# A change to a kernel

A Trainium2 kernel in Tile for eight cores. Each change is traced through the code before it is run; then its result is given, and at the end why.

## The inputs

From the reference program:

~~~python
kernel_name = 'mk_seq_postln_d1_jaxref_r8_c7cab3'
_drawn_inputs = setup_float32
def setup_float32(seed: int=0):
    np.random.seed(seed)
    _w = jnp.asarray
    def _L0_attn_setup():
        import jax, jax.numpy as jnp
        import numpy as np
        B, S, D = (2, 256, 512)
        NH, NKV = (32, 8)
        HD = D // NH
        N_REP = NH // NKV
        key = jax.random.key(0)
        ks = jax.random.split(key, 5)
        scale = 0.02
        return {'x': jax.random.normal(ks[0], (B, S, D), dtype=jnp.float32), 'wq': jax.random.normal(ks[1], (D, NH * HD), dtype=jnp.float32) * scale, 'wk': jax.random.normal(ks[2], (D, NKV * HD), dtype=jnp.float32) * scale, 'wv': jax.random.normal(ks[3], (D, NKV * HD), dtype=jnp.float32) * scale, 'wo': jax.random.normal(ks[4], (NH * HD, D), dtype=jnp.float32) * scale}
    _L0_attn_in = _L0_attn_setup()
    def _L0_ffn_setup():
        import jax, jax.numpy as jnp
        import numpy as np
        DIM = 512
        INTER = 1792
        SPARSITY = 32
        RANK = 16
        key = jax.random.key(0)
        ks = jax.random.split(key, 5)
        B, T = (32, 1)
        x = jax.random.normal(ks[0], (B, T, DIM), dtype=jnp.float32)
        c1_w = jax.random.normal(ks[1], (RANK, DIM), dtype=jnp.float32) * (1.0 / np.sqrt(DIM))
        c2_w = jax.random.normal(ks[2], (INTER, RANK), dtype=jnp.float32) * (1.0 / np.sqrt(RANK))
        w1 = jax.random.normal(ks[3], (INTER, DIM), dtype=jnp.float32) * (1.0 / np.sqrt(DIM))
        w2t = jax.random.normal(ks[4], (INTER, DIM), dtype=jnp.float32) * (1.0 / np.sqrt(INTER))
        return {'x': x, 'c1_w': c1_w, 'c2_w': c2_w, 'w1': w1, 'w2t': w2t}
    _L0_ffn_in = _L0_ffn_setup()
    _d = {'L0_attn_x': _L0_attn_in['x'], 'L0_attn_wq': _L0_attn_in['wq'], 'L0_attn_wk': _L0_attn_in['wk'], 'L0_attn_wv': _L0_attn_in['wv'], 'L0_attn_wo': _L0_attn_in['wo'], 'L0_ffn_c1_w': _L0_ffn_in['c1_w'], 'L0_ffn_c2_w': _L0_ffn_in['c2_w'], 'L0_ffn_w1': _L0_ffn_in['w1'], 'L0_ffn_w2t': _L0_ffn_in['w2t']}
    _x0 = _d['L0_attn_x']
    _d['L0_attn_x'] = jax.random.normal(jax.random.fold_in(jax.random.key(0), 1), (4, 512, 512), dtype=_x0.dtype)
    del _x0
    return _d
def setup_float32(seed=0):
    import zlib
    import numpy as np
    out = dict(_drawn_inputs(seed))
    spreads = {}
    factors = {'L0_attn_wq': 6.906, 'L0_attn_wk': 6.764, 'L0_attn_wv': 3.314, 'L0_attn_wo': 3.225}
    for name, (base, spread) in spreads.items():
        noise = np.random.default_rng([zlib.crc32(name.encode()), seed]).standard_normal(out[name].shape)
        drawn = base * np.exp(spread * noise) if base else spread * noise
        out[name] = jnp.asarray(drawn.astype(out[name].dtype))
    for name, factor in factors.items():
        out[name] = (out[name] * factor).astype(out[name].dtype)
    return out
def setup_inputs():
    return {k: jnp.asarray(v).astype(jnp.bfloat16) for k, v in setup_float32(0).items()}
~~~

## The kernel

This version passes the check below.

~~~python
import concourse.bass as bass
from concourse import mybir
from concourse.masks import make_identity
BF = mybir.dt.bfloat16
FH = mybir.dt.float16
F32 = mybir.dt.float32
ACT = mybir.ActivationFunctionType
ALU = mybir.AluOpType
AX = mybir.AxisListType
def input_shard_spec():
    return {"L0_attn_x": (("core_a", "core_b"), None, None)}
def kernel(tc, ins, outs):
    nc = tc.nc
    x = ins["L0_attn_x"]
    wq, wk, wv, wo = (ins["L0_attn_w" + c] for c in "qkvo")
    c1, c2, w1, w2 = (ins["L0_ffn_" + c] for c in ("c1_w", "c2_w", "w1", "w2t"))
    out = outs[0]
    pid = nc.partition_id()
    half = pid % 2
    with (
        tc.sbuf_pool(name="const", bufs=1) as const,
        tc.sbuf_pool(name="work", bufs=2) as work,
        tc.psum_pool(name="psum", bufs=2) as psum,
    ):
        x_sb = const.tile([128, 4, 512], BF, name="x_sb")
        for t in range(4):
            nc.sync.dma_start(out=x_sb[:, t, :], in_=x[0, t * 128:(t + 1) * 128, :])
        wk_sb = const.tile([128, 4, 128], BF, name="wk_sb")
        nc.scalar.dma_start(out=wk_sb[:], in_=wk[:, :].rearrange("(t p) n -> p t n", p=128))
        wq_sb = const.tile([128, 4, 512], BF, name="wq_sb")
        nc.scalar.dma_start(out=wq_sb[:], in_=wq[:, :].rearrange("(t p) n -> p t n", p=128))
        wv_sb = const.tile([128, 4, 128], BF, name="wv_sb")
        nc.scalar.dma_start(out=wv_sb[:], in_=wv[:, :].rearrange("(t p) n -> p t n", p=128))
        id_bf = const.tile([128, 128], BF, name="id_bf")
        make_identity(nc, id_bf[:])
        id_fh = const.tile([128, 128], FH, name="id_fh")
        make_identity(nc, id_fh[:])
        par_m = const.tile([128, 2], F32, name="par_m")
        nc.vector.reduce_sum(
            out=par_m[:], in_=id_fh[:].rearrange("p (i par d) -> p par i d", par=2, d=16), axis=AX.XY
        )
        v_aug = const.tile([128, 4, 8, 17], BF, name="v_aug")
        nc.gpsimd.memset(v_aug[:], 1.0)
        x_own = const.tile([128, 2, 512], BF, name="x_own")
        nc.gpsimd.dma_start(
            out=x_own[:],
            in_=x[0, bass.ds(half * 256, 256), :].rearrange("(c p) n -> p c n", p=128),
        )
        wo_sb = const.tile([128, 4, 512], BF, name="wo_sb")
        nc.sync.dma_start(out=wo_sb[:], in_=wo[:, :].rearrange("(t p) n -> p t n", p=128))
        c1_sb = const.tile([32, 512], BF, name="c1_sb")
        c2_sb = const.tile([128, 14, 32], BF, name="c2_sb")
        for j in range(2):
            nc.sync.dma_start(out=c1_sb[16 * j:16 * j + 16, :], in_=c1[:, :])
            nc.sync.dma_start(
                out=c2_sb[:, :, 16 * j:16 * j + 16], in_=c2[:, :].rearrange("(t p) n -> p t n", p=128)
            )
        w1T = const.tile([128, 4, 1792], BF, name="w1T")
        nc.sync.dma_start_transpose(out=w1T[:], in_=w1[:, :])
        w2_sb = const.tile([128, 14, 512], BF, name="w2_sb")
        nc.sync.dma_start(out=w2_sb[:], in_=w2[:, :].rearrange("(t p) n -> p t n", p=128))
        xT = const.tile([128, 4, 512], BF, name="xT")
        for t in range(4):
            pt = psum.tile([128, 4, 128], BF, name="pt", tag="mm")
            for d in range(4):
                nc.tensor.transpose(pt[:, d, :], x_sb[:, t, d * 128:(d + 1) * 128], id_bf[:])
            nc.vector.tensor_copy(out=xT[:, :, t * 128:(t + 1) * 128], in_=pt[:])
        KT = const.tile([128, 2, 512], FH, name="KT")
        pk = psum.tile([128, 512], F32, name="pk", tag="mm")
        for d in range(4):
            nc.tensor.matmul(pk[:], wk_sb[:, d, :], xT[:, d, :], start=d == 0, stop=d == 3)
        for par in range(2):
            nc.vector.tensor_scalar(
                out=KT[:, par, :], in0=pk[:], scalar1=par_m[:, par:par + 1], scalar2=None, op0=ALU.mult
            )
        QT = const.tile([128, 2, 4, 128], FH, name="QT")
        wq_r = const.tile([128, 4, 4, 128], BF, name="wq_r")
        wq_v = wq_sb[:].rearrange("p t (g r d) -> p r t g d", g=8, r=4)
        for r in range(4):
            (nc.vector if r % 2 == 0 else nc.gpsimd).tensor_copy(
                out=wq_r[:, r].rearrange("p t (g d) -> p t g d", g=8), in_=wq_v[:, r]
            )
        for r in range(4):
            pq = psum.tile([128, 2, 128], F32, name="pq", tag="mm")
            for d in range(4):
                nc.tensor.matmul(
                    pq[:].rearrange("p c q -> p (c q)"), wq_r[:, r, d, :], xT[:, d, bass.ds(half * 256, 256)],
                    start=d == 0, stop=d == 3,
                )
            nc.vector.tensor_copy(out=QT[:, :, r, :], in_=pq[:])
        for t in range(4):
            pv = psum.tile([128, 128], F32, name="pv", tag="mm")
            for d in range(4):
                nc.tensor.matmul(pv[:], xT[:, d, t * 128:(t + 1) * 128], wv_sb[:, d, :], start=d == 0, stop=d == 3)
            nc.vector.tensor_copy(out=v_aug[:, t, :, 0:16], in_=pv[:].rearrange("p (g d) -> p g d", g=8))
        c1T = const.tile([128, 4, 32], BF, name="c1T")
        pc = psum.tile([128, 4, 32], BF, name="pc", tag="mm")
        for d in range(4):
            nc.tensor.transpose(pc[:, d, :], c1_sb[:, d * 128:(d + 1) * 128], id_bf[:32, :32])
        nc.vector.tensor_copy(out=c1T[:], in_=pc[:])
        c2T = const.tile([32, 14, 128], BF, name="c2T")
        for hh in range(2):
            pc2 = psum.tile([32, 7, 128], BF, name="pc2", tag="mm")
            for n in range(7):
                nc.tensor.transpose(pc2[:, n, :], c2_sb[:, hh * 7 + n, :], id_bf[:])
            nc.vector.tensor_copy(out=c2T[:, hh * 7:hh * 7 + 7, :], in_=pc2[:])
        c2T_f = c2T[:].rearrange("p n i -> p (n i)")
        lo_m = const.tile([32, 1], F32, name="lo_m")
        nc.vector.tensor_copy(out=lo_m[:], in_=par_m[:32, 1:2])
        fin = const.tile([128, 2, 512], BF, name="fin")
        def layer_norm(dst, src, tag):
            st = work.tile([128, 6], F32, name="st", tag="st")
            nc.vector.bn_stats(out=st[:], in_=src)
            mv = work.tile([128, 2], F32, name="mv", tag="mv")
            nc.vector.bn_aggr(out=mv[:], in_=st[:])
            rs = work.tile([128, 1], F32, name="rs", tag="rs")
            nc.vector.tensor_scalar(out=rs[:], in0=mv[:, 1:2], scalar1=1e-5, scalar2=None, op0=ALU.add)
            nc.scalar.activation(rs[:], rs[:], ACT.Ln)
            nc.scalar.activation(rs[:], rs[:], ACT.Exp, scale=-0.5)
            nc.vector.tensor_scalar(
                out=dst, in0=src, scalar1=mv[:, 0:1], scalar2=rs[:], op0=ALU.subtract, op1=ALU.mult
            )
        def attention(c):
            On = work.tile([128, 4, 2, 4, 16], BF, name="On", tag="On")
            for par in range(2):
                po = psum.tile([128, 4, 4, 17], F32, name="po", tag="po", bufs=1)
                for kt in range(4):
                    for ib in range(2):
                        sc = psum.tile([128, 2, 512], F32, name="sc", tag="sc")
                        for j in range(2):
                            i = ib * 2 + j
                            nc.tensor.matmul(
                                sc[:, j, :],
                                KT[32 * i:32 * i + 32, par, kt * 128:(kt + 1) * 128],
                                QT[32 * i:32 * i + 32, c].rearrange("p r q -> p (r q)"),
                                start=True, stop=True,
                            )
                        P = work.tile([128, 2, 4, 128], BF, name="P", tag="P", bufs=4)
                        nc.scalar.activation(
                            P[:].rearrange("p j r q -> p (j r q)"), sc[:].rearrange("p j n -> p (j n)"),
                            ACT.Exp, scale=0.25,
                        )
                        for j in range(2):
                            i = ib * 2 + j
                            for r in range(4):
                                nc.tensor.matmul(
                                    po[:, i, r, :], P[:, j, r, :], v_aug[:, kt, 2 * i + par, :],
                                    start=(kt == 0 and i == 0 and r == 0),
                                    stop=(kt == 3 and i == 3 and r == 3),
                                    skip_group_check=True,
                                )
                rl = work.tile([128, 4, 4, 1], F32, name="rl", tag="rl")
                nc.vector.reciprocal(out=rl[:], in_=po[:, :, :, 16:17])
                nc.vector.tensor_tensor(
                    out=On[:, :, par], in0=po[:, :, :, 0:16], in1=rl[:].to_broadcast([128, 4, 4, 16]), op=ALU.mult
                )
            return On
        def post(c, On):
            Of = On[:].rearrange("p i a r d -> p (i a r d)")
            pot = psum.tile([128, 4, 128], BF, name="pot", tag="mm")
            for m in range(4):
                nc.tensor.transpose(pot[:, m, :], Of[:, m * 128:(m + 1) * 128], id_bf[:])
            OT = work.tile([128, 4, 128], BF, name="OT", tag="OT")
            nc.vector.tensor_copy(out=OT[:], in_=pot[:])
            pw = psum.tile([128, 512], F32, name="pw", tag="mm")
            for m in range(4):
                nc.tensor.matmul(pw[:], OT[:, m, :], wo_sb[:, m, :], start=m == 0, stop=m == 3)
            y = work.tile([128, 512], F32, name="y", tag="y")
            nc.vector.tensor_tensor(out=y[:], in0=pw[:], in1=x_own[:, c, :], op=ALU.add)
            x1 = work.tile([128, 512], FH, name="x1", tag="x1")
            layer_norm(x1[:], y[:], "a")
            pxt = psum.tile([128, 4, 128], FH, name="pxt", tag="mm")
            for d in range(4):
                nc.tensor.transpose(pxt[:, d, :], x1[:, d * 128:(d + 1) * 128], id_fh[:])
            x1T = work.tile([128, 4, 128], FH, name="x1T", tag="x1T")
            nc.vector.tensor_copy(out=x1T[:], in_=pxt[:])
            ptt = psum.tile([32, 128], F32, name="ptt", tag="mm")
            for d in range(4):
                nc.tensor.matmul(ptt[:], c1T[:, d, :], x1T[:, d, :], start=d == 0, stop=d == 3)
            thi = work.tile([32, 128], BF, name="thi", tag="thi")
            nc.vector.tensor_copy(out=thi[:], in_=ptt[:])
            nc.vector.tensor_scalar(out=thi[:], in0=thi[:], scalar1=lo_m[:], scalar2=None, op0=ALU.mult)
            tt = work.tile([32, 128], BF, name="tt", tag="tt")
            nc.vector.tensor_tensor(out=tt[:], in0=ptt[:], in1=thi[:], op=ALU.subtract)
            hm = work.tile([128, 1792], BF, name="hm", tag="hm")
            for n in range(4):
                sl = slice(n * 448, n * 448 + 448)
                pi = psum.tile([128, 14, 32], F32, name="pi", tag="mm")
                nc.tensor.matmul(pi[:].rearrange("p b s -> p (b s)"), tt[:], c2T_f[:, sl], start=True, stop=True)
                mx = work.tile([128, 14, 1], F32, name="mx", tag="mx")
                nc.vector.reduce_max(out=mx[:], in_=pi[:], axis=AX.X)
                mk = work.tile([128, 14, 32], BF, name="mk", tag="mk")
                nc.vector.tensor_tensor(out=mk[:], in0=pi[:], in1=mx[:].to_broadcast([128, 14, 32]), op=ALU.is_equal)
                ph = psum.tile([128, 448], F32, name="ph", tag="mm")
                for d in range(4):
                    nc.tensor.matmul(ph[:], x1T[:, d, :], w1T[:, d, sl], start=d == 0, stop=d == 3)
                nc.vector.scalar_tensor_tensor(
                    out=hm[:, sl], in0=ph[:], scalar=0.0, in1=mk[:].rearrange("p b s -> p (b s)"),
                    op0=ALU.max, op1=ALU.mult,
                )
            hT = work.tile([128, 14, 128], BF, name="hT", tag="hT")
            for a, b in ((0, 4), (4, 8), (8, 12), (12, 14)):
                pht = psum.tile([128, 4, 128], BF, name="pht", tag="mm")
                for n in range(a, b):
                    nc.tensor.transpose(pht[:, n - a, :], hm[:, n * 128:(n + 1) * 128], id_bf[:])
                nc.vector.tensor_copy(out=hT[:, a:b, :], in_=pht[:, 0:b - a, :])
            pf = psum.tile([128, 512], F32, name="pf", tag="mm")
            for n in range(14):
                nc.tensor.matmul(pf[:], hT[:, n, :], w2_sb[:, n, :], start=n == 0, stop=n == 13)
            z = work.tile([128, 512], F32, name="z", tag="y")
            nc.vector.tensor_tensor(out=z[:], in0=pf[:], in1=x1[:], op=ALU.add)
            layer_norm(fin[:, c, :], z[:], "b")
        On0 = attention(0)
        post(0, On0)
        On1 = attention(1)
        post(1, On1)
        every = const.tile([128, 8, 1024], BF, name="every")
        with tc.collective(replica_groups=[list(range(8))], shared_outs=[every[:]], sems=1) as cc:
            (recv,) = cc.sems
            cc.remote_dma_broadcast_einops(
                every[:], fin[:].rearrange("p c n -> p (c n)"), remote_sem=recv, repeat="R p f -> S p R f"
            )
            cc.wait_inc(recv, 16, acquire=[every[:]])
        flat = out[:, :, :].flatten_outer_dims().rearrange("(r c p) n -> p r c n", r=8, c=2)
        for r in range(8):
            nc.sync.dma_start(out=flat[:, r], in_=every[:, r, :].rearrange("p (c n) -> p c n", c=2))
~~~

## The check

Each version is built for the chip and then run in the instruction-level simulator with its race detector on. The run must end, and the outputs must be finite and agree with the reference within bounds. A version can fail by a data race, a semaphore race, a deadlock, NaN or inf, wrong values, a read of memory that it has not written, or a refusal by the build. The simulator fills memory that was never written with NaN and refuses most reads of bytes that still belong to an earlier tile. Tile gives a tile its slot at its first write; tiles of one tag take their slots in the order in which the code first writes them, while other ready work may be reordered; a deadlock over slots is found when the kernel is built.

## Change 1, to the kernel above

~~~diff
--- before.py
+++ after.py
@@ -1,5 +1,6 @@
 import concourse.bass as bass
 from concourse import mybir
+from concourse.libnrt import PhysicalAddress, get_dma_mask_from_physical, logical_to_physical_core_id
 from concourse.masks import make_identity
 BF = mybir.dt.bfloat16
 FH = mybir.dt.float16
@@ -7,6 +8,7 @@
 ACT = mybir.ActivationFunctionType
 ALU = mybir.AluOpType
 AX = mybir.AxisListType
+ENG = mybir.EngineType
 def input_shard_spec():
     return {"L0_attn_x": (("core_a", "core_b"), None, None)}
 def kernel(tc, ins, outs):
@@ -17,37 +19,23 @@
     out = outs[0]
     pid = nc.partition_id()
     half = pid % 2
+    nc.scalar.preload_act_table_set("exp_and_others")
     with (
         tc.sbuf_pool(name="const", bufs=1) as const,
         tc.sbuf_pool(name="work", bufs=2) as work,
         tc.psum_pool(name="psum", bufs=2) as psum,
+        tc.manual_schedule(engines={ENG.PE, ENG.Activation, ENG.DVE, ENG.SP}),
     ):
-        x_sb = const.tile([128, 4, 512], BF, name="x_sb")
-        for t in range(4):
-            nc.sync.dma_start(out=x_sb[:, t, :], in_=x[0, t * 128:(t + 1) * 128, :])
+        xT = const.tile([128, 4, 512], BF, name="xT")
+        nc.sync.dma_start_transpose(out=xT[:], in_=x[0])
         wk_sb = const.tile([128, 4, 128], BF, name="wk_sb")
         nc.scalar.dma_start(out=wk_sb[:], in_=wk[:, :].rearrange("(t p) n -> p t n", p=128))
         wq_sb = const.tile([128, 4, 512], BF, name="wq_sb")
         nc.scalar.dma_start(out=wq_sb[:], in_=wq[:, :].rearrange("(t p) n -> p t n", p=128))
         wv_sb = const.tile([128, 4, 128], BF, name="wv_sb")
         nc.scalar.dma_start(out=wv_sb[:], in_=wv[:, :].rearrange("(t p) n -> p t n", p=128))
-        id_bf = const.tile([128, 128], BF, name="id_bf")
-        make_identity(nc, id_bf[:])
-        id_fh = const.tile([128, 128], FH, name="id_fh")
-        make_identity(nc, id_fh[:])
-        par_m = const.tile([128, 2], F32, name="par_m")
-        nc.vector.reduce_sum(
-            out=par_m[:], in_=id_fh[:].rearrange("p (i par d) -> p par i d", par=2, d=16), axis=AX.XY
-        )
-        v_aug = const.tile([128, 4, 8, 17], BF, name="v_aug")
-        nc.gpsimd.memset(v_aug[:], 1.0)
-        x_own = const.tile([128, 2, 512], BF, name="x_own")
-        nc.gpsimd.dma_start(
-            out=x_own[:],
-            in_=x[0, bass.ds(half * 256, 256), :].rearrange("(c p) n -> p c n", p=128),
-        )
-        wo_sb = const.tile([128, 4, 512], BF, name="wo_sb")
-        nc.sync.dma_start(out=wo_sb[:], in_=wo[:, :].rearrange("(t p) n -> p t n", p=128))
+        w1T = const.tile([128, 4, 1792], BF, name="w1T")
+        nc.sync.dma_start_transpose(out=w1T[:], in_=w1[:, :])
         c1_sb = const.tile([32, 512], BF, name="c1_sb")
         c2_sb = const.tile([128, 14, 32], BF, name="c2_sb")
         for j in range(2):
@@ -55,125 +43,134 @@
             nc.sync.dma_start(
                 out=c2_sb[:, :, 16 * j:16 * j + 16], in_=c2[:, :].rearrange("(t p) n -> p t n", p=128)
             )
-        w1T = const.tile([128, 4, 1792], BF, name="w1T")
-        nc.sync.dma_start_transpose(out=w1T[:], in_=w1[:, :])
+        wo_sb = const.tile([128, 4, 512], BF, name="wo_sb")
+        nc.sync.dma_start(out=wo_sb[:], in_=wo[:, :].rearrange("(t p) n -> p t n", p=128))
         w2_sb = const.tile([128, 14, 512], BF, name="w2_sb")
         nc.sync.dma_start(out=w2_sb[:], in_=w2[:, :].rearrange("(t p) n -> p t n", p=128))
-        xT = const.tile([128, 4, 512], BF, name="xT")
-        for t in range(4):
-            pt = psum.tile([128, 4, 128], BF, name="pt", tag="mm")
-            for d in range(4):
-                nc.tensor.transpose(pt[:, d, :], x_sb[:, t, d * 128:(d + 1) * 128], id_bf[:])
-            nc.vector.tensor_copy(out=xT[:, :, t * 128:(t + 1) * 128], in_=pt[:])
-        KT = const.tile([128, 2, 512], FH, name="KT")
-        pk = psum.tile([128, 512], F32, name="pk", tag="mm")
+        x_own = const.tile([128, 2, 512], BF, name="x_own")
+        nc.sync.dma_start(
+            out=x_own[:],
+            in_=x[0, bass.ds(half * 256, 256), :].rearrange("(c p) n -> p c n", p=128),
+        )
+        warm = const.tile([128, 512], BF, name="warm")
+        nc.vector.memset(warm[:], 0.0)
+        nhalf = const.tile([128, 1], F32, name="nhalf")
+        nc.vector.memset(nhalf[:], -0.5)
+        id_bf = const.tile([128, 128], BF, name="id_bf")
+        make_identity(nc, id_bf[:])
+        id_fh = const.tile([128, 128], FH, name="id_fh")
+        make_identity(nc, id_fh[:])
+        v_aug = const.tile([128, 4, 8, 17], BF, name="v_aug")
+        nc.gpsimd.memset(v_aug[:], 1.0)
+        head_m = const.tile([128, 8], F32, name="head_m")
+        nc.vector.reduce_sum(
+            out=head_m[:], in_=id_bf[:].rearrange("p (g d) -> p g d", d=16), axis=AX.X
+        )
+        lo_m = const.tile([32, 1], F32, name="lo_m")
+        nc.vector.tensor_copy(out=lo_m[:], in_=head_m[:32, 1:2])
+        wps = psum.tile([128, 512], F32, name="wps", tag="mm")
+        for _ in range(9):
+            nc.tensor.matmul(wps[:], warm[:, 0:128], warm[:], start=True, stop=True)
+        pk = psum.tile([128, 512], F32, name="pk", tag="S")
         for d in range(4):
             nc.tensor.matmul(pk[:], wk_sb[:, d, :], xT[:, d, :], start=d == 0, stop=d == 3)
-        for par in range(2):
+        KT = const.tile([128, 512], FH, name="KT")
+        nc.vector.tensor_copy(out=KT[:], in_=pk[:])
+        KM = const.tile([128, 8, 512], FH, name="KM")
+        def kmask(g):
             nc.vector.tensor_scalar(
-                out=KT[:, par, :], in0=pk[:], scalar1=par_m[:, par:par + 1], scalar2=None, op0=ALU.mult
-            )
-        QT = const.tile([128, 2, 4, 128], FH, name="QT")
+                out=KM[:, g, :], in0=KT[:], scalar1=head_m[:, g:g + 1], scalar2=None, op0=ALU.mult
+            )
+        kmask(0)
         wq_r = const.tile([128, 4, 4, 128], BF, name="wq_r")
         wq_v = wq_sb[:].rearrange("p t (g r d) -> p r t g d", g=8, r=4)
         for r in range(4):
             (nc.vector if r % 2 == 0 else nc.gpsimd).tensor_copy(
                 out=wq_r[:, r].rearrange("p t (g d) -> p t g d", g=8), in_=wq_v[:, r]
             )
-        for r in range(4):
-            pq = psum.tile([128, 2, 128], F32, name="pq", tag="mm")
-            for d in range(4):
-                nc.tensor.matmul(
-                    pq[:].rearrange("p c q -> p (c q)"), wq_r[:, r, d, :], xT[:, d, bass.ds(half * 256, 256)],
-                    start=d == 0, stop=d == 3,
-                )
-            nc.vector.tensor_copy(out=QT[:, :, r, :], in_=pq[:])
-        for t in range(4):
+        QT = const.tile([128, 2, 4, 128], FH, name="QT")
+        def q_proj(c):
+            pq = psum.tile([128, 4, 128], F32, name="pq", tag="mm")
+            for r in range(4):
+                for d in range(4):
+                    nc.tensor.matmul(
+                        pq[:, r, :], wq_r[:, r, d, :], xT[:, d, bass.ds(half * 256 + c * 128, 128)],
+                        start=(r == 0 and d == 0), stop=(r == 3 and d == 3), skip_group_check=True,
+                    )
+            nc.vector.tensor_copy(out=QT[:, c], in_=pq[:])
+        def v_proj(t):
             pv = psum.tile([128, 128], F32, name="pv", tag="mm")
             for d in range(4):
                 nc.tensor.matmul(pv[:], xT[:, d, t * 128:(t + 1) * 128], wv_sb[:, d, :], start=d == 0, stop=d == 3)
             nc.vector.tensor_copy(out=v_aug[:, t, :, 0:16], in_=pv[:].rearrange("p (g d) -> p g d", g=8))
+        q_proj(0)
+        kmask(1)
         c1T = const.tile([128, 4, 32], BF, name="c1T")
-        pc = psum.tile([128, 4, 32], BF, name="pc", tag="mm")
-        for d in range(4):
-            nc.tensor.transpose(pc[:, d, :], c1_sb[:, d * 128:(d + 1) * 128], id_bf[:32, :32])
-        nc.vector.tensor_copy(out=c1T[:], in_=pc[:])
         c2T = const.tile([32, 14, 128], BF, name="c2T")
-        for hh in range(2):
-            pc2 = psum.tile([32, 7, 128], BF, name="pc2", tag="mm")
-            for n in range(7):
-                nc.tensor.transpose(pc2[:, n, :], c2_sb[:, hh * 7 + n, :], id_bf[:])
-            nc.vector.tensor_copy(out=c2T[:, hh * 7:hh * 7 + 7, :], in_=pc2[:])
         c2T_f = c2T[:].rearrange("p n i -> p (n i)")
-        lo_m = const.tile([32, 1], F32, name="lo_m")
-        nc.vector.tensor_copy(out=lo_m[:], in_=par_m[:32, 1:2])
+        def small_weights():
+            for t in range(1, 4):
+                v_proj(t)
+                yield
+            kmask(2)
+            kmask(3)
+            q_proj(1)
+            yield
+            kmask(4)
+            kmask(5)
+            pc = psum.tile([128, 4, 32], BF, name="pc", tag="mm")
+            for d in range(4):
+                nc.tensor.transpose(pc[:, d, :], c1_sb[:, d * 128:(d + 1) * 128], id_bf[:32, :32])
+            nc.vector.tensor_copy(out=c1T[:], in_=pc[:])
+            yield
+            kmask(6)
+            kmask(7)
+            for hh in range(2):
+                pc2 = psum.tile([32, 7, 128], BF, name="pc2", tag="mm")
+                for n in range(7):
+                    nc.tensor.transpose(pc2[:, n, :], c2_sb[:, hh * 7 + n, :], id_bf[:])
+                    if n == 3:
+                        yield
+                nc.vector.tensor_copy(out=c2T[:, hh * 7:hh * 7 + 7, :], in_=pc2[:])
+                yield
         fin = const.tile([128, 2, 512], BF, name="fin")
-        def layer_norm(dst, src, tag):
+        def layer_norm(dst, src):
             st = work.tile([128, 6], F32, name="st", tag="st")
             nc.vector.bn_stats(out=st[:], in_=src)
             mv = work.tile([128, 2], F32, name="mv", tag="mv")
             nc.vector.bn_aggr(out=mv[:], in_=st[:])
             rs = work.tile([128, 1], F32, name="rs", tag="rs")
-            nc.vector.tensor_scalar(out=rs[:], in0=mv[:, 1:2], scalar1=1e-5, scalar2=None, op0=ALU.add)
-            nc.scalar.activation(rs[:], rs[:], ACT.Ln)
-            nc.scalar.activation(rs[:], rs[:], ACT.Exp, scale=-0.5)
+            nc.gpsimd.tensor_scalar(out=rs[:], in0=mv[:, 1:2], scalar1=1e-5, scalar2=None, op0=ALU.add)
+            nc.gpsimd.tensor_tensor(out=rs[:], in0=rs[:], in1=nhalf[:], op=ALU.pow)
+            yield
             nc.vector.tensor_scalar(
                 out=dst, in0=src, scalar1=mv[:, 0:1], scalar2=rs[:], op0=ALU.subtract, op1=ALU.mult
             )
-        def attention(c):
-            On = work.tile([128, 4, 2, 4, 16], BF, name="On", tag="On")
-            for par in range(2):
-                po = psum.tile([128, 4, 4, 17], F32, name="po", tag="po", bufs=1)
-                for kt in range(4):
-                    for ib in range(2):
-                        sc = psum.tile([128, 2, 512], F32, name="sc", tag="sc")
-                        for j in range(2):
-                            i = ib * 2 + j
-                            nc.tensor.matmul(
-                                sc[:, j, :],
-                                KT[32 * i:32 * i + 32, par, kt * 128:(kt + 1) * 128],
-                                QT[32 * i:32 * i + 32, c].rearrange("p r q -> p (r q)"),
-                                start=True, stop=True,
-                            )
-                        P = work.tile([128, 2, 4, 128], BF, name="P", tag="P", bufs=4)
-                        nc.scalar.activation(
-                            P[:].rearrange("p j r q -> p (j r q)"), sc[:].rearrange("p j n -> p (j n)"),
-                            ACT.Exp, scale=0.25,
-                        )
-                        for j in range(2):
-                            i = ib * 2 + j
-                            for r in range(4):
-                                nc.tensor.matmul(
-                                    po[:, i, r, :], P[:, j, r, :], v_aug[:, kt, 2 * i + par, :],
-                                    start=(kt == 0 and i == 0 and r == 0),
-                                    stop=(kt == 3 and i == 3 and r == 3),
-                                    skip_group_check=True,
-                                )
-                rl = work.tile([128, 4, 4, 1], F32, name="rl", tag="rl")
-                nc.vector.reciprocal(out=rl[:], in_=po[:, :, :, 16:17])
-                nc.vector.tensor_tensor(
-                    out=On[:, :, par], in0=po[:, :, :, 0:16], in1=rl[:].to_broadcast([128, 4, 4, 16]), op=ALU.mult
-                )
-            return On
-        def post(c, On):
-            Of = On[:].rearrange("p i a r d -> p (i a r d)")
+        On = [const.tile([128, 8, 4, 16], BF, name=f"On{c}") for c in range(2)]
+        def post(c, tail):
+            Of = On[c][:].rearrange("p g r d -> p (g r d)")
             pot = psum.tile([128, 4, 128], BF, name="pot", tag="mm")
             for m in range(4):
                 nc.tensor.transpose(pot[:, m, :], Of[:, m * 128:(m + 1) * 128], id_bf[:])
             OT = work.tile([128, 4, 128], BF, name="OT", tag="OT")
             nc.vector.tensor_copy(out=OT[:], in_=pot[:])
+            yield
             pw = psum.tile([128, 512], F32, name="pw", tag="mm")
             for m in range(4):
                 nc.tensor.matmul(pw[:], OT[:, m, :], wo_sb[:, m, :], start=m == 0, stop=m == 3)
+                if m == 1:
+                    yield
             y = work.tile([128, 512], F32, name="y", tag="y")
             nc.vector.tensor_tensor(out=y[:], in0=pw[:], in1=x_own[:, c, :], op=ALU.add)
             x1 = work.tile([128, 512], FH, name="x1", tag="x1")
-            layer_norm(x1[:], y[:], "a")
+            yield from layer_norm(x1[:], y[:])
+            yield
             pxt = psum.tile([128, 4, 128], FH, name="pxt", tag="mm")
             for d in range(4):
                 nc.tensor.transpose(pxt[:, d, :], x1[:, d * 128:(d + 1) * 128], id_fh[:])
             x1T = work.tile([128, 4, 128], FH, name="x1T", tag="x1T")
             nc.vector.tensor_copy(out=x1T[:], in_=pxt[:])
+            yield
             ptt = psum.tile([32, 128], F32, name="ptt", tag="mm")
             for d in range(4):
                 nc.tensor.matmul(ptt[:], c1T[:, d, :], x1T[:, d, :], start=d == 0, stop=d == 3)
@@ -182,45 +179,139 @@
             nc.vector.tensor_scalar(out=thi[:], in0=thi[:], scalar1=lo_m[:], scalar2=None, op0=ALU.mult)
             tt = work.tile([32, 128], BF, name="tt", tag="tt")
             nc.vector.tensor_tensor(out=tt[:], in0=ptt[:], in1=thi[:], op=ALU.subtract)
+            yield
             hm = work.tile([128, 1792], BF, name="hm", tag="hm")
-            for n in range(4):
+            mks = []
+            def inter(n):
                 sl = slice(n * 448, n * 448 + 448)
                 pi = psum.tile([128, 14, 32], F32, name="pi", tag="mm")
                 nc.tensor.matmul(pi[:].rearrange("p b s -> p (b s)"), tt[:], c2T_f[:, sl], start=True, stop=True)
                 mx = work.tile([128, 14, 1], F32, name="mx", tag="mx")
                 nc.vector.reduce_max(out=mx[:], in_=pi[:], axis=AX.X)
                 mk = work.tile([128, 14, 32], BF, name="mk", tag="mk")
-                nc.vector.tensor_tensor(out=mk[:], in0=pi[:], in1=mx[:].to_broadcast([128, 14, 32]), op=ALU.is_equal)
+                nc.vector.tensor_tensor(
+                    out=mk[:], in0=pi[:], in1=mx[:].to_broadcast([128, 14, 32]), op=ALU.is_equal
+                )
+                mks.append(mk)
+            def hid(n):
+                sl = slice(n * 448, n * 448 + 448)
                 ph = psum.tile([128, 448], F32, name="ph", tag="mm")
                 for d in range(4):
                     nc.tensor.matmul(ph[:], x1T[:, d, :], w1T[:, d, sl], start=d == 0, stop=d == 3)
+                    if d == 1:
+                        yield
                 nc.vector.scalar_tensor_tensor(
-                    out=hm[:, sl], in0=ph[:], scalar=0.0, in1=mk[:].rearrange("p b s -> p (b s)"),
+                    out=hm[:, sl], in0=ph[:], scalar=0.0, in1=mks[n][:].rearrange("p b s -> p (b s)"),
                     op0=ALU.max, op1=ALU.mult,
                 )
+            inter(0)
+            yield
+            for n in range(4):
+                if n < 3:
+                    inter(n + 1)
+                    yield
+                yield from hid(n)
+                yield
             hT = work.tile([128, 14, 128], BF, name="hT", tag="hT")
-            for a, b in ((0, 4), (4, 8), (8, 12), (12, 14)):
-                pht = psum.tile([128, 4, 128], BF, name="pht", tag="mm")
+            for a, b in ((0, 5), (5, 10), (10, 14)):
+                pht = psum.tile([128, 5, 128], BF, name="pht", tag="mm")
                 for n in range(a, b):
                     nc.tensor.transpose(pht[:, n - a, :], hm[:, n * 128:(n + 1) * 128], id_bf[:])
-                nc.vector.tensor_copy(out=hT[:, a:b, :], in_=pht[:, 0:b - a, :])
+                if tail:
+                    nc.scalar.copy(hT[:, a:b, :], pht[:, 0:b - a, :])
+                else:
+                    nc.vector.tensor_copy(out=hT[:, a:b, :], in_=pht[:, 0:b - a, :])
+                yield
             pf = psum.tile([128, 512], F32, name="pf", tag="mm")
             for n in range(14):
                 nc.tensor.matmul(pf[:], hT[:, n, :], w2_sb[:, n, :], start=n == 0, stop=n == 13)
+                if n % 2 == 1:
+                    yield
             z = work.tile([128, 512], F32, name="z", tag="y")
             nc.vector.tensor_tensor(out=z[:], in0=pf[:], in1=x1[:], op=ALU.add)
-            layer_norm(fin[:, c, :], z[:], "b")
-        On0 = attention(0)
-        post(0, On0)
-        On1 = attention(1)
-        post(1, On1)
-        every = const.tile([128, 8, 1024], BF, name="every")
+            yield from layer_norm(fin[:, c, :], z[:])
+        units = [(c, g, kp) for c in range(2) for g in range(8) for kp in range(2)]
+        S, P, po = {}, {}, {}
+        def scores(u):
+            c, g, kp = units[u]
+            s = psum.tile([128, 2, 512], F32, name="s", tag="S")
+            for j in range(2):
+                kt = kp * 2 + j
+                nc.tensor.matmul(
+                    s[:, j, :], KM[:, g, kt * 128:(kt + 1) * 128], QT[:, c].rearrange("p r q -> p (r q)"),
+                    start=True, stop=True,
+                )
+            S[u] = s
+        def exps(u):
+            p = work.tile([128, 2, 4, 128], BF, name="P", tag="P", bufs=3)
+            nc.scalar.activation(
+                p[:].rearrange("p j r q -> p (j r q)"), S.pop(u)[:].rearrange("p j n -> p (j n)"), ACT.Exp, scale=0.25
+            )
+            P[u] = p
+        def pv(u):
+            c, g, kp = units[u]
+            if g % 4 == 0 and kp == 0:
+                po[c, g // 4] = psum.tile([128, 4, 4, 17], F32, name="po", tag="po")
+            o = po[c, g // 4]
+            p = P.pop(u)
+            for j in range(2):
+                for r in range(4):
+                    first = g % 4 == 0 and kp == 0 and j == 0 and r == 0
+                    last = g % 4 == 3 and kp == 1 and j == 1 and r == 3
+                    nc.tensor.matmul(
+                        o[:, g % 4, r, :], p[:, j, r, :], v_aug[:, kp * 2 + j, g, :],
+                        start=first, stop=last, skip_group_check=True,
+                    )
+            if g % 4 == 3 and kp == 1:
+                rl = work.tile([128, 4, 4, 1], F32, name="rl", tag="rl")
+                nc.vector.reciprocal(out=rl[:], in_=o[:, :, :, 16:17])
+                nc.vector.tensor_tensor(
+                    out=On[c][:, g - 3:g + 1], in0=o[:, :, :, 0:16],
+                    in1=rl[:].to_broadcast([128, 4, 4, 16]), op=ALU.mult,
+                )
+        queue = [small_weights()]
+        def fill(n):
+            while n and queue:
+                try:
+                    next(queue[0])
+                    n -= 1
+                except StopIteration:
+                    queue.pop(0)
+        scores(0)
+        v_proj(0)
+        for u in range(32):
+            exps(u)
+            if u + 1 < 32:
+                scores(u + 1)
+            if u >= 1:
+                pv(u - 1)
+            if u == 17:
+                queue.append(post(0, False))
+            fill(1 if u < 17 else 3)
+        pv(31)
+        fill(1000)
+        queue.append(post(1, True))
+        fill(1000)
+        every = const.tile([128, 7, 1024], BF, name="every")
+        fin_f = fin[:].rearrange("p c n -> p (c n)")
         with tc.collective(replica_groups=[list(range(8))], shared_outs=[every[:]], sems=1) as cc:
             (recv,) = cc.sems
-            cc.remote_dma_broadcast_einops(
-                every[:], fin[:].rearrange("p c n -> p (c n)"), remote_sem=recv, repeat="R p f -> S p R f"
-            )
-            cc.wait_inc(recv, 16, acquire=[every[:]])
+            masks = [get_dma_mask_from_physical(logical_to_physical_core_id(r), logical_to_physical_core_id(0)) for r in range(1, 8)]
+            total = sum(bin(m).count("1") for m in masks)
+            for arm in tc.SwitchCoreId([ENG.Pool]):
+                rank = arm.logical % 8
+                root = logical_to_physical_core_id(arm.logical - rank, arm.node_id_4)
+                if rank == 0:
+                    cc.wait_entry_barrier(synchronizes=[every[:]])
+                    cc.wait_inc(recv, total, acquire=[every[:]])
+                else:
+                    pa = PhysicalAddress.from_phys(root)
+                    cc.remote_dma(
+                        every[:, rank - 1, :], fin_f, remote_sem=recv, pid=pa.pnc, routing_id=pa.rid,
+                        dma_engine_mask=get_dma_mask_from_physical(arm.pa.phys, root),
+                    )
         flat = out[:, :, :].flatten_outer_dims().rearrange("(r c p) n -> p r c n", r=8, c=2)
-        for r in range(8):
-            nc.sync.dma_start(out=flat[:, r], in_=every[:, r, :].rearrange("p (c n) -> p c n", c=2))
+        for c in range(2):
+            nc.sync.dma_start(out=flat[:, 0, c], in_=fin[:, c])
+        for r in range(1, 8):
+            nc.sync.dma_start(out=flat[:, r], in_=every[:, r - 1, :].rearrange("p (c n) -> p c n", c=2))
~~~

### Trace

1. The diff, in its order.
- Imports of physical-core helpers; `ENG`; `preload_act_table_set("exp_and_others")`; `tc.manual_schedule` over PE, Activation, DVE and SP.
- `xT` now comes from a transposing DMA; `x_sb` and the PE transposes are gone. The other loads are reordered, and `x_own` moves to SP.
- New tiles: `warm`, `nhalf`, `head_m` [128,8], `KM` [128,8,512], and a flat `KT`. `wps` (tag mm) takes nine warm-up matmuls; `pk` moves to tag S.
- `q_proj(c)` packs four r groups in one bank. `v_proj(t)` and `kmask(g)` become functions, and most of their calls move into the generator `small_weights`.
- `layer_norm` uses Pool `pow`; `post` becomes a generator; `hT` is copied in groups 5/5/4, by ScalarE in the tail.
- Attention becomes 32 units with `scores`, `exps`, `pv`, and `fill` between them. Tags: S bufs 2, P bufs 3, po bufs 2.
- Gather: `every` [128,7,1024], remote DMA to rank 0 only, and new output DMAs.

2. PSUM space. Tag mm holds tiles of at most 2048 bytes (`pq` is 4*128*4 = 2048, `pht` is 5*128*2 = 1280), so 2 slots of 1 bank. Tag S is 2*512*4 = 4096 bytes, 2 slots of 2 banks. Tag po is 4*4*17*4 = 1088 bytes, padded to one bank, 2 slots. The sum is 2 + 4 + 2 = 8 banks, exactly the PSUM.

3. Does `q_proj` lose partial sums, with `start=(r == 0 and d == 0)` only? The Trainium skill's PSUM page says that the first flagged matmul clears the bits of the whole bank on the written quadrants, and that a later unflagged one overwrites where the bit is clear. Group r=1, d=0 meets clear bits in columns 128 to 255 and overwrites; d=1 to 3 add. r=3 covers columns 384 to 511 in the same way. `po` has one start at g%4==0, kp=0, j=0, r=0, and its other 17-column groups are disjoint. Both sums are right.

4. Do the two SP transposes corrupt each other? `xT` and `w1T` are both issued from `nc.sync`, which is one stream. The skill's hazard concerns two different streams, so this one does not arise.

5. Head mask. `head_m[p, g]` sums identity columns 16g to 16g+15 of row p, giving 1 when p//16 == g. `KM[:, g]` is then K with other heads zeroed, and a full K=128 contraction against `QT` gives head group g. `lo_m = head_m[:32, 1:2]` is 1 for partitions 16 to 31, as `par_m[:32, 1:2]` was there. The bf16 identity sums into an fp32 output.

6. Layer norm: `rs` = (var + 1e-5) to the power -0.5, from [128,1] operands in SBUF on Pool. Pool touches no PSUM here. The second instruction reads what the first wrote in the same partitions, which the same Q7 core serves. The skill does not say whether Pool has `pow`.

7. The order of producers and consumers now depends on `fill`, so the count of `next` calls decides. Before the loop: `kmask(0)`, `q_proj(0)`, `kmask(1)`, `scores(0)`, `v_proj(0)`. For u < 17 each trip runs `exps(u)`, `scores(u+1)`, `pv(u-1)`, then `fill(1)`, which is one `next`. The generator's steps are: #1 `v_proj(1)`; #2 `v_proj(2)`; #3 `v_proj(3)`; #4 `kmask(2)`, `kmask(3)`, `q_proj(1)`; #5 `kmask(4)`, `kmask(5)`, c1T; #6 `kmask(6)`, `kmask(7)` and the first half of pc2; #7 to #9 the rest of c2T.

8. First trips, with `units[u]` = (c, g, kp).
- u=0: `scores(1)`, g=0, `KM[:, 0]` is written. Fill runs #1.
- u=1: `scores(2)`, g=1, `KM[:, 1]` is written. `pv(0)` reads `v_aug` t=0 and 1, both written. Fill runs #2, `v_proj(2)`.
- u=2: `scores(3)`, g=1. `pv(1)` is unit (0,0,1) and reads t = 2 and 3. Only `v_proj(2)` has been issued; `v_proj(3)` is step #3, run by the fill at the end of this trip.

9. What does `pv(1)` read in `v_aug[:, 3, 0, :]`? The memset wrote 1.0 to the whole tile, so the 16 V columns hold ones. Dependencies follow the traced order, so `v_proj(3)`'s copy is a write after that read. The c=0, g=0 outputs take ones in place of V for the last 128 keys: finite and wrong.

10. u=3: `exps(3)`, then `scores(4)`. `units[4]` is (0, 2, 0), so g=2 and the operand is `KM[:, 2, kt * 128:(kt + 1) * 128]` for kt 0 and 1. Which line has written `KM[:, 2]`? Only `kmask(2)` does, and it is in step #4. The fills of u=0, 1 and 2 ran three steps, the third stopping at the yield after `v_proj(3)`. Step #4 runs in the fill at the end of u=3, after `scores(4)`.

11. Could scheduling hoist `kmask(2)` above `scores(4)`? The trace records the read first and the write second, which is write-after-read, so the write has to follow. PE and DVE are also under manual order. `KM` has its slot from `kmask(0)`, but nothing has written the bytes of slice 2. The matmul therefore takes never-written SBUF as its stationary operand, which the simulator holds as NaN.

12. Other slices. g=3 is first read by `scores(6)` in trip u=5, after #4 at u=3. g=4 is first read by `scores(8)` at u=7, after #5 at u=4. g=6 is first read by `scores(12)` at u=11, after #6 at u=5. c=1 is first read by `scores(16)` at u=15, with `q_proj(1)` done at u=3. Only g=2, kp=0, c=0 is early.

13. Slots in the middle and at the end. `scores(u+1)` takes the S slot of unit u-1, whose Exp is already issued. P has three slots, and `exps(u)` needs `pv(u-3)` done, issued in trip u-2. `pv(16)` opens the third `po` after the first one's reciprocal and multiply in `pv(7)`. `post(0)` joins at u=17, when `pv(15)` has been issued in trip 16 and `On[0]` is complete. After u=31, `pv(31)` precedes `post(1)`. No cycle appears.

14. Gather. Rank 0 waits for `total` increments from seven senders, and the other ranks only send. Yet the last loop reads `every` on all eight cores, and on ranks 1 to 7 no printed line writes it. That is a further unwritten read, later than the one in step 10. Whether those cores' outputs are compared is not in the printed lines.

15. Ranking. The read of `KM[:, 2]` in `scores(4)` is fixed by the traced order and happens on every schedule. The ones in `v_aug` would show only in final values, and NaN from the unwritten slice overtakes them through Exp and `po`. The forecast is a failure by reading memory never written, with NaN as its visible consequence.

Verdict before the run: it reads memory that it has not written, or goes out of bounds (chance of passing: 3 in 100).

### Result

The version read memory that it had not written, or went out of bounds.

~~~text
concourse.bass_interp.WorkerFailure: Worker process crashed during simulation: 1 (exit code 1), 2 (exit code 1), 3 (exit code 1), 4 (exit code 1), 5 (exit code 1), 6 (exit code 1), 7 (exit code 1), 8 (exit code 1)
Worker 1 raised RuntimeError: Attempt to read data for sbuf tensor KM_172 (id: 24) accessed memory that's uninitialized
(The other workers' errors are in this exception's `raised`, and on stderr.)
~~~

## Trying a fix

Step 10 found it: `KM_172` is `KM`, whose slice 2 `scores(4)` reads before `kmask(2)`. The fill order must supply that mask one trip earlier, and `v_proj(3)` before `pv(1)`, the slip of step 9. Taking `v_proj(1)` out of `small_weights` does both.

~~~diff
--- before.py
+++ after.py
@@ -110,5 +110,5 @@
         c2T_f = c2T[:].rearrange("p n i -> p (n i)")
         def small_weights():
-            for t in range(1, 4):
+            for t in range(2, 4):
                 v_proj(t)
                 yield
@@ -280,4 +280,5 @@
         scores(0)
         v_proj(0)
+        v_proj(1)
         for u in range(32):
             exps(u)
~~~

The fills of u=0 and u=1 now run `v_proj(2)` and `v_proj(3)`, before `pv(1)` in trip 2. The fill of u=2 runs `kmask(2)`, `kmask(3)` and `q_proj(1)`, before `scores(4)` in trip 3. Later steps only move earlier, and no tile or slot is added. The main risk is hidden behind the first fault: ranks 1 to 7 read `every`, which no printed line writes there, and their arms may be refused. Chance of passing: 62 in 100.

The patched version read memory that it had not written, or went out of bounds.

~~~text
concourse.bass_interp.WorkerFailure: Worker process crashed during simulation: 3 (exit code 1)
Worker 3 raised RuntimeError: Attempt to read data for sbuf tensor every_978 (id: 114) accessed memory that's uninitialized
~~~

### A second try, on top of the first

The first fault is gone: worker 3 no longer stops at `KM` but at `every_978`, which is `every`. The run shows the gather named in step 14, which the first patch left alone. In the `SwitchCoreId` arms only rank 0 announces and acquires `every`; the seven other arms run `remote_dma` towards `root`, so all seven slices arrive in rank 0's copy. The last loop stands after the join, and every core runs it. On rank 3 and its like `every[:, r - 1, :]` has had no writer, and a wait for a padded count supplies no bytes. Those cores also store their own `fin` as block 0. A repair can give each core all eight blocks, since each stores the whole output. The broadcast does so, with 8 senders adding 2 each, 16 in all.

~~~diff
--- before.py
+++ after.py
@@ -294,25 +294,13 @@
         queue.append(post(1, True))
         fill(1000)
-        every = const.tile([128, 7, 1024], BF, name="every")
+        every = const.tile([128, 8, 1024], BF, name="every")
         fin_f = fin[:].rearrange("p c n -> p (c n)")
         with tc.collective(replica_groups=[list(range(8))], shared_outs=[every[:]], sems=1) as cc:
             (recv,) = cc.sems
-            masks = [get_dma_mask_from_physical(logical_to_physical_core_id(r), logical_to_physical_core_id(0)) for r in range(1, 8)]
-            total = sum(bin(m).count("1") for m in masks)
-            for arm in tc.SwitchCoreId([ENG.Pool]):
-                rank = arm.logical % 8
-                root = logical_to_physical_core_id(arm.logical - rank, arm.node_id_4)
-                if rank == 0:
-                    cc.wait_entry_barrier(synchronizes=[every[:]])
-                    cc.wait_inc(recv, total, acquire=[every[:]])
-                else:
-                    pa = PhysicalAddress.from_phys(root)
-                    cc.remote_dma(
-                        every[:, rank - 1, :], fin_f, remote_sem=recv, pid=pa.pnc, routing_id=pa.rid,
-                        dma_engine_mask=get_dma_mask_from_physical(arm.pa.phys, root),
-                    )
+            cc.remote_dma_broadcast_einops(
+                every[:], fin_f, remote_sem=recv, repeat="R p f -> S p R f"
+            )
+            cc.wait_inc(recv, 16, acquire=[every[:]])
         flat = out[:, :, :].flatten_outer_dims().rearrange("(r c p) n -> p r c n", r=8, c=2)
-        for c in range(2):
-            nc.sync.dma_start(out=flat[:, 0, c], in_=fin[:, c])
-        for r in range(1, 8):
-            nc.sync.dma_start(out=flat[:, r], in_=every[:, r - 1, :].rearrange("p (c n) -> p c n", c=2))
+        for r in range(8):
+            nc.sync.dma_start(out=flat[:, r], in_=every[:, r, :].rearrange("p (c n) -> p c n", c=2))
~~~

Every core now receives all eight slices, its own among them, and its eight stores wait for the 16 counts through `acquire`. This is the passing kernel's gather, and `every` grows by only 2048 bytes per partition. The attention schedule, the transposing loads and the Pool `pow` stay. New risk is small: the broadcast now runs beside `manual_schedule`, which leaves Pool out, and the output values have not yet been compared in any run. Chance of passing: 88 in 100.

The patched version passed the check.

The pass shows that no unwritten read is left and that the values agree (not run on a chip). It cures both faults. The `v_proj(3)` half was not tested alone. Given up are the send to rank 0 only and the direct stores from `fin`. If only rank 0's output counts, which no printed line says, its arm could hold the stores. "On rank 3" is unproven: "Worker 3" is one of workers 1 to 8, while ranks are 0 to 7.

## Why change 1 failed

The check's own rule decides: bytes must be written before they are read. Tile tracks dependencies in the order in which the code issues the accesses, so a later mask cannot move ahead of an earlier read. Before the change, `KT` was written in full for both `par` values before any attention matmul was issued.

A chip would be harmed too (not run), because the code makes the matmul take leftover SBUF contents as keys, giving wrong scores for that group.

The second fault follows a rule of the collective: waiting for a count orders later reads of the acquired buffer, but it puts no bytes there; a send into that core's copy, or a write by the core itself, has to do that, and ranks 1 to 7 had neither. Padding an arm's count at the join fills nothing. Before the change, each core's broadcast wrote into the buffer of all eight cores, so each core's stores had data.

The trace in hindsight. The forecast was right. Steps 10 and 11 decided it, and they hold. Step 15 is false in "with NaN as its visible consequence": the run stopped on a RuntimeError at the read, and no NaN was reported. Steps 8 and 9 name a fault in `v_aug` that no run showed by itself; the patched version lacks it, because `v_proj(3)` now runs in the fill of trip u=1. Step 14 was right about the unwritten `every`, and the next run stopped there. Step 6's doubt about `pow` is settled for build and simulator by the pass, not for the chip.

To carry over. When straight-line setup moves into a generator advanced a fixed number of steps per trip, count for each slice the trip that writes it and the first trip that reads it. Include reads issued one unit ahead, and place the fill call within the trip. When a broadcast becomes a gather to one core, check each reader on the other cores too.
